# A change to a kernel

A Trainium2 kernel in Tile for eight cores. Each change is traced through the code before it is run; then its result is given, and at the end why.

## The inputs

From the reference program:

~~~python
kernel_name = 'mk_adj_resnorm_d2_adj_128_ea44a4'
_drawn_inputs = setup_float32
def setup_float32(seed: int = 0):
    np.random.seed(seed)
    _w = jnp.asarray
    def _rec_inputs():
        import jax
        import jax.numpy as jnp
        _gk = jax.random.key(0)
        x = -0.000929 + 1 * jax.random.normal(jax.random.fold_in(_gk, 1), (8192, 128), jnp.float32)
        _w = (1.0 + jnp.arange(8192, dtype=jnp.float32)) ** -0.5
        _w = _w / _w.mean()
        _pij = jnp.clip(0.000976562 * _w[:, None] * _w[None, :], 0.0, 1.0)
        _a = jax.random.uniform(jax.random.fold_in(_gk, 2), (8192, 8192)) < _pij
        _a = jnp.logical_or(_a, jnp.swapaxes(_a, -1, -2))
        _a = jnp.logical_or(_a, jnp.eye(8192, dtype=bool))
        _af = _a.astype(jnp.float32)
        _af = _af * jax.random.uniform(jax.random.fold_in(_gk, 3), (8192, 8192), jnp.float32, 0.05, 5.41998)
        adj = _af
        return x, adj
    x, adj = _rec_inputs()
    def _L0_gnn_setup():
        import jax, jax.numpy as jnp
        import numpy as np
        IN_F, OUT_F = (128, 128)
        R, LEV, N = (2, 2, 8192)
        JD = (R - 1) * LEV + 1
        key = jax.random.key(0)
        ks = jax.random.split(key, 7)
        x = jax.random.normal(ks[0], (N, IN_F), dtype=jnp.float32)
        d_list = jax.random.uniform(ks[1], (JD, N), dtype=jnp.float32)
        U = jax.random.normal(ks[2], (N, N), dtype=jnp.float32)
        Vt = jax.random.normal(ks[3], (N, N), dtype=jnp.float32)
        bound = float(np.sqrt(6.0 / (IN_F + OUT_F)))
        weight = jax.random.uniform(ks[4], (IN_F, OUT_F), dtype=jnp.float32, minval=-bound, maxval=bound)
        filt = jax.random.uniform(ks[5], (JD, N), dtype=jnp.float32, minval=0.9, maxval=1.1)
        bias = jnp.zeros((OUT_F,), dtype=jnp.float32)
        return {'x': x, 'd_list': d_list, 'U': U, 'Vt': Vt, 'weight': weight, 'filt': filt, 'bias': bias}
    _L0_gnn_all = _L0_gnn_setup()
    _L0_gnn_in = {k: v for k, v in _L0_gnn_all.items() if k in ('d_list', 'weight', 'filt', 'bias', )}
    del _L0_gnn_all
    def _L1_gnn_setup():
        import jax, jax.numpy as jnp
        import numpy as np
        N, E, D = (8192, 8192, 128)
        key = jax.random.key(0)
        k1, k2 = jax.random.split(key)
        X = jax.random.normal(k1, (N, D), dtype=jnp.float32)
        H = jax.random.uniform(k2, (N, E), dtype=jnp.float32)
        return {'X': X, 'H': H}
    _L1_gnn_all = _L1_gnn_setup()
    _L1_gnn_in = {k: v for k, v in _L1_gnn_all.items() if k in ()}
    del _L1_gnn_all
    return {
        "x": x,
        "adj": adj,
        "L0_gnn_d_list": _L0_gnn_in["d_list"],
        "L0_gnn_weight": _L0_gnn_in["weight"],
        "L0_gnn_filt": _L0_gnn_in["filt"],
        "L0_gnn_bias": _L0_gnn_in["bias"],
    }
def setup_float32(seed=0):
    import zlib
    import numpy as np
    out = dict(_drawn_inputs(seed))
    spreads = {'L0_gnn_bias': (0.0, 0.1)}
    factors = {}
    for name, (base, spread) in spreads.items():
        noise = np.random.default_rng([zlib.crc32(name.encode()), seed]).standard_normal(out[name].shape)
        drawn = base * np.exp(spread * noise) if base else spread * noise
        out[name] = jnp.asarray(drawn.astype(out[name].dtype))
    for name, factor in factors.items():
        out[name] = (out[name] * factor).astype(out[name].dtype)
    return out
def setup_inputs():
    return {k: jnp.asarray(v).astype(jnp.bfloat16) for k, v in setup_float32(0).items()}
~~~

## The kernel

This version passes the check below.

~~~python
import contextlib
import concourse.bass as bass
import concourse.tile as tile
from concourse import mybir
from concourse.replica_groups import get_cc_xor_peer_info
BF = mybir.dt.bfloat16
F32 = mybir.dt.float32
ALU = mybir.AluOpType
ACTF = mybir.ActivationFunctionType
GROUPS = [list(range(8))]
P = 128
KB = 1024
EPS = 1e-5
PEO = {mybir.EngineType.PE}
DVE_ACT = {mybir.EngineType.DVE, mybir.EngineType.Activation}
def input_shard_spec():
    ax = ("core_a", "core_b", "hbm")
    return {
        "L0_gnn_d_list": (None, ax),
        "L0_gnn_filt": (None, ax),
    }
def kernel(tc, ins, outs):
    nc = tc.nc
    x, adj = ins["x"], ins["adj"]
    dl, fl = ins["L0_gnn_d_list"], ins["L0_gnn_filt"]
    w, bias = ins["L0_gnn_weight"], ins["L0_gnn_bias"]
    out = outs[0]
    sync_dep = mybir.DependencyInfo(mybir.DependencyClass.Sync, mybir.DependencyReason.DATA)
    with (
        tc.sbuf_pool(name="big", bufs=1) as big,
        tc.sbuf_pool(name="small", bufs=1) as sm,
        tc.psum_pool(name="ps", bufs=1) as pp,
    ):
        at = [big.tile([P, 32, P, 2], BF, name=f"at{k}", offset=16 * KB * k) for k in range(8)]
        xt = big.tile([P, 32, 256], BF, name="xt", offset=128 * KB)
        NST = 5
        STG = 144 * KB
        z = [big.tile([P, 8, P], BF, name=f"z{k}", offset=164 * KB + 2 * KB * k) for k in range(8)]
        h = [big.tile([P, 4, 8, 130], BF, name=f"h{g}", offset=180 * KB + g * 8320) for g in range(2)]
        zl = [sm.tile([P, P], BF, name=f"zl{k}", tag="zl", bufs=2) for k in range(8)]
        hl = [sm.tile([P, 4, P], BF, name=f"hl{g}") for g in range(2)]
        yt = [sm.tile([P, P], BF, name=f"yt{k}") for k in range(2)]
        wt = sm.tile([P, P], BF, name="wt")
        ones = sm.tile([1, P], BF, name="ones")
        zeros = sm.tile([1, P], BF, name="zeros")
        sT = sm.tile([P, 8, 32], F32, name="sT")
        xb = sm.tile([P, 8, P], F32, name="xb")
        epst = sm.tile([P, 1], F32, name="epst")
        warm = sm.tile([P, 1], F32, name="warm")
        LATE = 112 * KB
        dd = big.tile([P, 3, 4, 64], BF, name="dd", offset=LATE)
        ff = big.tile([P, 3, 4, 64], BF, name="ff", offset=LATE + 1536)
        s3 = big.tile([P, 3, 256], F32, name="s3", offset=LATE + 3 * KB)
        s4 = big.tile([P, 256], F32, name="s4", offset=LATE + 6 * KB)
        bt = big.tile([1, P], BF, name="bt", offset=LATE + 7 * KB)
        bsb = big.tile([P, P], F32, name="bsb", offset=LATE + 8 * KB)
        xo = big.tile([P, 4, 256], BF, name="xo", offset=LATE + 9 * KB)
        xv = x[:, :].rearrange("(r m q e) f -> r q m (e f)", r=8, m=32, q=16, e=2)
        for r in range(8):
            nc.scalar.dma_start(out=xt[16 * r : 16 * r + 16, 0:16], in_=xv[r][:, 0:16])
        pid = nc.sync.partition_id()
        arow = adj[bass.ds(pid * 1024, 1024), :].rearrange("(c s q e) (d j) -> c e s d q j", c=4, s=4, q=32, e=2, d=4)
        acol = adj[:, bass.ds(pid * 1024, 1024)].rearrange("(r c p e) j -> c e p r j", r=8, c=4, p=P, e=2)
        ov = out[:, :].rearrange("(r c p e) f -> c p r (e f)", r=8, c=4, p=P, e=2)
        rows = []
        def throttle(d, q, n):
            if len(q) >= n:
                tc.add_manual_dep(d.ins, q[-n].ins.name, sync_dep, reason="throttle")
            q.append(d)
        def load_chunk(k):
            for c in range(4):
                n = 4 * k + c
                st = big.tile([P, 2048], BF, name=f"st{n}", offset=STG + 4 * KB * (n % NST))
                for d in (0, 2):
                    throttle(nc.sync.dma_start(out=st[32 * d : 32 * d + 64], in_=arow[k // 2, k % 2, c, d : d + 2]), rows, 4)
                nc.vector.transpose(
                    at[k][:].rearrange("p m i e -> p m (i e)").bitcast(F32)[:, :, 32 * c : 32 * c + 32],
                    st[:].bitcast(F32).rearrange("p (a m q) -> p m a q", a=2, q=16),
                )
        nc.gpsimd.memset(epst[:], EPS)
        nc.gpsimd.memset(dd[:], 0.0)
        nc.gpsimd.memset(ff[:], 0.0)
        nc.gpsimd.memset(ones[:], 1.0)
        nc.gpsimd.memset(zeros[:], 0.0)
        for g in range(2):
            nc.gpsimd.memset(h[g][:, :, :, 128:130], 1.0)
        load_chunk(0)
        for r in range(8):
            nc.sync.dma_start(out=xt[16 * r : 16 * r + 16, 16:32], in_=xv[r][:, 16:32])
        for c in range(4):
            for t, src in ((dd, dl), (ff, fl)):
                nc.gpsimd.dma_start(out=t[32 * c : 32 * c + 1], in_=src[:, :].rearrange("l (k a j) -> a l k j", k=4, a=4)[c].unsqueeze(0))
        nc.gpsimd.dma_start(out=wt[:], in_=w[:, :])
        nc.gpsimd.dma_start(out=bt[:], in_=bias[:].unsqueeze(0))
        nc.vector.tensor_tensor(s3[:], dd[:].rearrange("p l k j -> p l (k j)"), ff[:].rearrange("p l k j -> p l (k j)"), ALU.mult)
        nc.vector.tensor_tensor(s3[:], s3[:], dd[:].rearrange("p l k j -> p l (k j)"), ALU.mult)
        nc.vector.tensor_tensor(s4[:], s3[:, 0, :], s3[:, 1, :], ALU.add)
        nc.vector.tensor_tensor(s4[:], s4[:], s3[:, 2, :], ALU.add)
        nc.vector.transpose(sT[:].rearrange("p (c e) q -> p c e q", e=2), s4[:].rearrange("p (c q e) -> p c e q", c=4, e=2))
        ps2 = [pp.tile([P, 4, P], F32, name=f"ps2_{g}") for g in range(2)]
        py2 = pp.tile([P, 2, 512], F32, name="py2", tag="py", bufs=1)
        wps = pp.tile([P, 512], F32, name="wps", tag="pz", bufs=1)
        wsb = big.tile([P, P], BF, name="wsb", offset=LATE + 14 * KB)
        nc.vector.memset(wsb[:], 0.0)
        invs = [sm.tile([P, 2], F32, name=f"inv{g}") for g in range(4)]
        for t in invs:
            nc.gpsimd.memset(t[:], 0.0)
        ps3 = []
        def new_ps3(g):
            t = pp.tile([P, 2, 129], F32, name=f"ps3_{g}", tag=("py" if g == 3 else f"ps3_{g}"), bufs=1)
            nc.tensor.matmul(t[:].rearrange("p a b -> p (a b)"), zeros[:], zeros[:, 0:1].to_broadcast([1, 258]), start=True, stop=False, skip_group_check=True)
            ps3.append(t)
        def stage1(k, i):
            py = py2[:, k % 2, 0:P]
            for n in range(64):
                nc.tensor.matmul(
                    py[:, i : i + 64],
                    xt[:, n // 2, 128 * (n % 2) : 128 * (n % 2) + 128],
                    at[k][:, n // 2, i : i + 64, n % 2],
                    start=(n == 0),
                    stop=(n == 63),
                )
            if i:
                nc.scalar.copy(yt[k % 2][:], py)
        last_zl = [None]
        def zmat(k, cc):
            pz = pp.tile([P, P], F32, name=f"pz{k}", tag="pz", bufs=1)
            nc.tensor.matmul(pz[:], yt[k % 2][:], wt[:], start=True, stop=True)
            last_zl[0] = nc.scalar.activation(zl[k][:], pz[:], ACTF.Copy, scale=sT[:, k, 0:1])
            cc.remote_dma_broadcast_einops(z[k][:], zl[k][:], remote_sem=cc.sems[k], repeat="R (a q) f -> S (R q) a f", sizes={"q": 16})
            cc.wait_inc(cc.sems[k], 16, acquire=[z[k][:]])
        def unit2(i, kz):
            for a in range(8):
                nc.tensor.matmul(
                    ps2[i // 4][:, i % 4, :],
                    at[i][:, 8 * (kz // 2) + a, :, kz % 2],
                    z[kz][:, a, :],
                    start=False,
                    stop=(kz == 7 and a == 7),
                    skip_group_check=True,
                )
        nc.scalar.activation(warm[:], epst[:], ACTF.Sqrt)
        order = contextlib.ExitStack()
        order.enter_context(tc.manual_schedule(engines=PEO))
        with tc.collective(replica_groups=GROUPS, shared_outs=[t[:] for t in z], sems=8) as cc:
            for k in range(1, 7):
                load_chunk(k)
                if k == 2:
                    nc.sync.dma_start(out=xo[:], in_=x[bass.ds(pid * 1024, 1024), :].rearrange("(c p e) f -> p c (e f)", c=4, e=2))
            for g in range(3):
                new_ps3(g)
            for g in range(2):
                nc.tensor.matmul(ps2[g][:].rearrange("p a b -> p (a b)"), zeros[:], zeros[:, 0:1].to_broadcast([1, 512]), start=True, stop=False, skip_group_check=True)
            for i in range(16):
                nc.tensor.matmul(wps[:], wsb[:], at[0][:, 0:16, 0:32, 0], start=True, stop=True)
            todo = []
            def units(n):
                todo.sort(key=lambda t: (t[0] // 4, t[1], t[0]))
                for u in todo[:n]:
                    unit2(*u)
                del todo[:n]
            plan = [(0, 0, 0), (1, 1, 0), (0, 1, 3), (0, 1, 5), (0, 1, 2), (1, 1, 2), (2, 1, 2), (2, 1, 0)]
            for k in range(8):
                if k == 4:
                    load_chunk(7)
                if k:
                    todo += [(i, k - 1) for i in range(k)]
                stage1(k, 0)
                units(plan[k][0])
                stage1(k, 64)
                todo += [(k, j) for j in range(k)]
                units(plan[k][1])
                zmat(k, cc)
                units(plan[k][2])
                if k == 2:
                    pb = pp.tile([P, P], F32, name="pb", tag="pz", bufs=1)
                    nc.tensor.matmul(pb[:], ones[:], bt[:], start=True, stop=True)
                    nc.scalar.copy(bsb[:], pb[:])
                    nc.gpsimd.tensor_tensor(xb[:], xo[:].rearrange("p c (e f) -> p (c e) f", e=2), bsb[:].unsqueeze(1).to_broadcast([P, 8, P]), ALU.add)
            n0 = sum(1 for u in todo if u[0] < 4) + 8
            todo = todo[:n0] + [(i, 7) for i in range(4)] + todo[n0:] + [(i, 7) for i in range(4, 8)]
            for u in todo:
                unit2(*u)
        soff = [144 * KB, 128 * KB] + [16 * KB * k for k in range(6)]
        slab = {}
        def load_slab(k, r0, nr, c0, nc_, off):
            t = big.tile([P, nr, nc_], BF, name=f"slab{k}_{r0}_{c0}", offset=off)
            d = nc.sync.dma_start(out=t[:], in_=acol[k // 2, k % 2][:, r0 : r0 + nr, c0 : c0 + nc_])
            throttle(d, rows, 4)
            for r in range(nr):
                for blk in range(c0 // 128, (c0 + nc_) // 128):
                    cl = 256 * (blk // 2) - c0 + blk % 2
                    slab[k, r0 + r, blk] = t[:, r, cl : cl + 255 : 2]
        for k in range(6):
            step = 1 if k < 2 else 2
            for r in range(0, 8, step):
                r = (r + 4) % 8 if k == 0 else r
                load_slab(k, r, step, 0, 1024, soff[k] + 2 * KB * r)
        for g in range(4):
            for k in (6, 7):
                step = 4 if (k, g) == (7, 3) else 8
                for r in range(0, 8, step):
                    load_slab(k, r, step, 256 * g, 256, soff[k] + 4 * KB * g + 512 * r)
        t1 = [big.tile([P, 4, P], F32, name=f"t1_{g}", offset=160 * KB + 2 * KB * g) for g in range(2)]
        h32 = [big.tile([P, 4, P], F32, name=f"h32_{g}", offset=LATE + 2 * KB * g) for g in range(2)]
        def ln(t, n, dst, nm):
            st6 = sm.tile([P, n, 6], F32, name=f"st6{nm}")
            mv = sm.tile([P, n, 2], F32, name=f"mv{nm}")
            rs = sm.tile([P, n], F32, name=f"rs{nm}")
            for q in range(n):
                nc.vector.bn_stats(st6[:, q, :], t[:, q, :])
            for q in range(n):
                nc.vector.bn_aggr(mv[:, q, :], st6[:, q, :])
            nc.scalar.activation(rs[:], mv[:, :, 1], ACTF.Sqrt, bias=epst[:, 0:1])
            nc.vector.reciprocal(rs[:], rs[:])
            for q in range(n):
                nc.vector.tensor_scalar(dst(q), t[:, q, :], mv[:, q, 0:1], rs[:, q : q + 1], ALU.subtract, ALU.mult)
            return mv, rs
        with tc.collective(replica_groups=GROUPS, shared_outs=[t[:, :, :, 0:128] for t in h], sems=2) as cc:
            for g in range(2):
                nc.vector.tensor_tensor(t1[g][:], ps2[g][:], xb[:, 4 * g : 4 * g + 4, :], ALU.add)
                mv, rs = ln(t1[g], 4, lambda q: hl[g][:, q, :], f"a{g}")
                cc.remote_dma_broadcast_einops(h[g][:, :, :, 0:128], hl[g][:], remote_sem=cc.sems[g], repeat="R p k f -> S p k R f")
                cc.wait_inc(cc.sems[g], 16, acquire=[h[g][:]])
                for q in range(4):
                    nc.gpsimd.tensor_scalar(h32[g][:, q, :], t1[g][:, q, :], mv[:, q, 0:1], rs[:, q : q + 1], ALU.subtract, ALU.mult)
        y = [big.tile([P, 2, P], F32, name=f"y{g}", offset=LATE + 8 * KB + KB * g) for g in range(4)]
        ob = [big.tile([P, 2, P], BF, name=f"ob{g}", offset=LATE + 12 * KB + 512 * g) for g in range(4)]
        og = [big.tile([P, 8, 256], BF, name=f"og{g}", offset=96 * KB + 4 * KB * g) for g in range(4)]
        with tc.collective(replica_groups=GROUPS, shared_outs=[t[:] for t in og], sems=4) as cc:
            def gather(g):
                for arm in tc.SwitchCoreId([mybir.EngineType.Pool]):
                    rank = arm.logical % 8
                    to = get_cc_xor_peer_info(arm.logical, rank, node_id_4=arm.node_id_4)
                    cc.remote_dma(
                        og[g][:, rank],
                        ob[g][:].rearrange("p a f -> p (a f)"),
                        remote_sem=cc.sems[g],
                        pid=to.peer_pid,
                        routing_id=to.peer_routing_id,
                        dma_engine_mask=to.peer_dma_mask,
                    )
                    if rank == 0:
                        n = sum(get_cc_xor_peer_info(arm.logical + r, r, node_id_4=arm.node_id_4).peer_dma_mask.bit_count() for r in range(8))
                        cc.wait_inc(cc.sems[g], n, acquire=[og[g][:]])
                nc.sync.dma_start(out=ov[g], in_=og[g][:], cond=pid == 0)
            new_ps3(3)
            def kt3(k, r, blks):
                for blk in blks:
                    nc.tensor.matmul(
                        ps3[blk // 2][:, blk % 2, :],
                        slab[k, r, blk],
                        h[k // 4][:, k % 4, r, 0:129],
                        start=False,
                        stop=(k == 7 and r == 7),
                        skip_group_check=True,
                    )
            for k in range(6):
                for r in range(8):
                    kt3(k, r, range(8))
            for g in range(4):
                for k in (6, 7):
                    for r in range(8):
                        kt3(k, r, (2 * g, 2 * g + 1))
            order.enter_context(tc.manual_schedule(engines=DVE_ACT))
            st6 = [sm.tile([P, 2, 6], F32, name=f"st6y{g}") for g in range(4)]
            mv = [sm.tile([P, 2, 2], F32, name=f"mvy{g}") for g in range(4)]
            rs = [sm.tile([P, 2], F32, name=f"rsy{g}") for g in range(4)]
            nm = [sm.tile([P, 2], F32, name=f"nmy{g}") for g in range(4)]
            fin = [sm.tile([P, 2], mybir.dt.int32, name=f"fin{g}") for g in range(4)]
            rec = [sm.tile([P, 2], F32, name=f"rec{g}") for g in range(4)]
            def degrees(g):
                nc.vector.reciprocal(rec[g][:], ps3[g][:, :, 128])
                nc.vector.tensor_scalar(fin[g][:], rec[g][:], 0.0, 0.0, ALU.mult, ALU.is_equal)
                nc.vector.copy_predicated(invs[g][:], fin[g][:], rec[g][:])
            degrees(0)
            for g in range(4):
                if g == 3:
                    degrees(3)
                for q in range(2):
                    nc.vector.scalar_tensor_tensor(
                        y[g][:, q, :], ps3[g][:, q, 0:128], invs[g][:, q : q + 1], h32[g // 2][:, 2 * (g % 2) + q, :], ALU.mult, ALU.add
                    )
                for q in range(2):
                    nc.vector.bn_stats(st6[g][:, q, :], y[g][:, q, :])
                for q in range(2):
                    nc.vector.bn_aggr(mv[g][:, q, :], st6[g][:, q, :])
                nc.scalar.activation(rs[g][:], mv[g][:, :, 1], ACTF.Sqrt, bias=epst[:, 0:1])
                if g < 2:
                    degrees(g + 1)
                nc.vector.reciprocal(rs[g][:], rs[g][:])
                nq = 1 if g == 3 else 2
                nc.vector.scalar_tensor_tensor(nm[g][:, 0:nq], mv[g][:, 0:nq, 0], -1.0, rs[g][:, 0:nq], ALU.mult, ALU.mult)
                for q in range(nq):
                    nc.scalar.activation(ob[g][:, q, :], y[g][:, q, :], ACTF.Identity, scale=rs[g][:, q : q + 1], bias=nm[g][:, q : q + 1])
                for q in range(nq, 2):
                    nc.vector.tensor_scalar(ob[g][:, q, :], y[g][:, q, :], mv[g][:, q, 0:1], rs[g][:, q : q + 1], ALU.subtract, ALU.mult)
                gather(g)
        order.close()
~~~

## The check

Each version is built for the chip and then run in the instruction-level simulator with its race detector on. The run must end, and the outputs must be finite and agree with the reference within bounds. A version can fail by a data race, a semaphore race, a deadlock, NaN or inf, wrong values, a read of memory that it has not written, or a refusal by the build. The simulator fills memory that was never written with NaN and refuses most reads of bytes that still belong to an earlier tile. Tile gives a tile its slot at its first write; tiles of one tag take their slots in the order in which the code first writes them, while other ready work may be reordered; a deadlock over slots is found when the kernel is built.

## Change 1, to the kernel above

~~~diff
--- before.py
+++ after.py
@@ -198,9 +198,8 @@
                 load_slab(k, r, step, 0, 1024, soff[k] + 2 * KB * r)
         for g in range(4):
             for k in (6, 7):
-                step = 4 if (k, g) == (7, 3) else 8
-                for r in range(0, 8, step):
-                    load_slab(k, r, step, 256 * g, 256, soff[k] + 4 * KB * g + 512 * r)
+                for r, n in ((0, 4), (4, 2), (6, 2)) if (k, g) == (7, 3) else ((0, 8),):
+                    load_slab(k, r, n, 256 * g, 256, soff[k] + 4 * KB * g + 512 * r)
         t1 = [big.tile([P, 4, P], F32, name=f"t1_{g}", offset=160 * KB + 2 * KB * g) for g in range(2)]
         h32 = [big.tile([P, 4, P], F32, name=f"h32_{g}", offset=LATE + 2 * KB * g) for g in range(2)]
         def ln(t, n, dst, nm):
@@ -266,7 +265,6 @@
             st6 = [sm.tile([P, 2, 6], F32, name=f"st6y{g}") for g in range(4)]
             mv = [sm.tile([P, 2, 2], F32, name=f"mvy{g}") for g in range(4)]
             rs = [sm.tile([P, 2], F32, name=f"rsy{g}") for g in range(4)]
-            nm = [sm.tile([P, 2], F32, name=f"nmy{g}") for g in range(4)]
             fin = [sm.tile([P, 2], mybir.dt.int32, name=f"fin{g}") for g in range(4)]
             rec = [sm.tile([P, 2], F32, name=f"rec{g}") for g in range(4)]
             def degrees(g):
@@ -285,15 +283,10 @@
                     nc.vector.bn_stats(st6[g][:, q, :], y[g][:, q, :])
                 for q in range(2):
                     nc.vector.bn_aggr(mv[g][:, q, :], st6[g][:, q, :])
-                nc.scalar.activation(rs[g][:], mv[g][:, :, 1], ACTF.Sqrt, bias=epst[:, 0:1])
+                nc.gpsimd.tensor_scalar(rs[g][:], mv[g][:, :, 1], EPS, -0.5, ALU.add, ALU.pow)
                 if g < 2:
                     degrees(g + 1)
-                nc.vector.reciprocal(rs[g][:], rs[g][:])
-                nq = 1 if g == 3 else 2
-                nc.vector.scalar_tensor_tensor(nm[g][:, 0:nq], mv[g][:, 0:nq, 0], -1.0, rs[g][:, 0:nq], ALU.mult, ALU.mult)
-                for q in range(nq):
-                    nc.scalar.activation(ob[g][:, q, :], y[g][:, q, :], ACTF.Identity, scale=rs[g][:, q : q + 1], bias=nm[g][:, q : q + 1])
-                for q in range(nq, 2):
+                for q in range(2):
                     nc.vector.tensor_scalar(ob[g][:, q, :], y[g][:, q, :], mv[g][:, q, 0:1], rs[g][:, q : q + 1], ALU.subtract, ALU.mult)
                 gather(g)
         order.close()
~~~

### Trace

1. The hunks in order.
 - Slab loads: for (k, g) = (7, 3) the pieces change from r 0–3 and 4–7 to r 0–3, 4–5 and 6–7. Every other pair keeps one piece of 8. The hunk touches tiles `slab7_*_768`, the `rows` throttle list and the sync queue.
 - `nm` (four [P, 2] F32 tiles) disappears.
 - `rs[g]` is now written by one `nc.gpsimd.tensor_scalar` (add EPS, pow -0.5). The ScalarE Sqrt and the VectorE reciprocal go.
 - The `nm` computation and the ScalarE Identity writes of `ob` go. VectorE `tensor_scalar` writes both q of `ob[g]` for every g.

2. Does the loop header parse as intended? `for r, n in ((0, 4), (4, 2), (6, 2)) if (k, g) == (7, 3) else ((0, 8),):` is a conditional expression that yields a tuple of pairs. For (6, 0) it gives the single pair (0, 8). For (7, 3) it gives three pairs. `n` becomes a name of `kernel`, but `load_chunk`, `stage1` and `gather` assign their own `n`, and `throttle`, `units` and `ln` take it as a parameter. No closure reads the outer one. `step` is still assigned in the `range(6)` loop, its only remaining reader.

3. Addresses: `soff` is [144, 128, 0, 16, 32, 48, 64, 80] KB, so `soff[7]` = 80 KB.
 - For g = 3 the base is 80 + 12 = 92 KB.
 - The piece r = 0, n = 4 takes 4·256·2 = 2048 bytes: 92–94 KB.
 - The piece r = 4, n = 2 starts at 92 KB + 512·4 = 94 KB and takes 1024 bytes.
 - The piece r = 6 starts at 95 KB and ends at 96 KB.
 - The first `og` begins at 96 KB, so nothing overlaps it.
 - For (6, 0): 64 KB, 8·512 = 4 KB, up to the next g at 68 KB. This is as before.

4. Does every key that `kt3` reads exist? `load_slab` fills `slab[k, r0 + r, blk]` for r < nr and blk 6, 7 when c0 = 768. The three pieces give r = 0..3, 4..5 and 6..7, all eight. For blk 7, `cl` = 768 - 768 + 1 = 1, and the slice 1:256:2 has 128 columns inside the 256-column row. The source `acol[3, 1][:, 4:6, 768:1024]` has shape [128, 2, 256], equal to the tile. The names `slab7_0_768`, `slab7_4_768` and `slab7_6_768` are distinct.

5. Throttle: one more DMA enters `rows`. `throttle(d, rows, 4)` makes each load depend on the load four places earlier. Every edge points back in program order, so the extra member closes no cycle. These tiles replace bytes of `at[5]`, whose readers are the `unit2(5, *)` and `stage1(5, *)` matmuls. Those come earlier in the manual PE order and do not need these slabs. The matmuls for (7, 3) read the tiles themselves, so the DMA completion is tracked per piece.

6. Is the Pool instruction legal for its memory? `mv[g]` and `rs[g]` come from `sm`, which is SBUF. PSUM stays out of it: `y` is produced by VectorE from `ps3`. Input `mv[g][:, :, 1]` is [P, 2] with step 2, and output `rs[g][:]` is [P, 2] F32. The scalars are immediates. The kernel already runs a two-op `nc.gpsimd.tensor_scalar` for `h32`, with subtract and mult.
 The new op is `ALU.pow`. The Trainium skill does not say which ALU ops GpSimd lacks, so the legality of pow there remains a residual risk rather than a shown fault.

7. Values: `bn_aggr` leaves mean at index 0 and variance at index 1, the index the removed Sqrt read. (var + 1e-5) ** -0.5 is the reciprocal of the old sqrt(var + eps). The variance is of 128 values of `y` = aggregate·inv + h32, where h32 is a normalised row. The base is positive because of EPS, so no NaN or inf arises from the power. For a column whose degree is zero, `invs` stays 0 and `y` is h32, again of useful variance.
 The Trainium skill gives loose accuracy for ScalarE's sqrt, so dropping it removes no needed precision.

8. `ob`: the old Identity gave y·rs + (-mean·rs). The new `tensor_scalar` gives (y - mean)·rs, the same expression. The pointer scalars `mv[g][:, q, 0:1]` and `rs[g][:, q : q + 1]` are both F32 and so share a dtype, as the Trainium skill's page on scalar operands requires of two pointer scalars. Trips: g = 0, q = 0 and 1 write `ob[0][:, 0]` and `ob[0][:, 1]`; g = 2 likewise; g = 3 likewise, where q = 1 already used this form. All 256 columns that `gather` sends are written.
 A search for `nm[` leaves none; `nm` in `ln` is that function's parameter.

9. Cross-engine order: VectorE writes `mv[g]`, Pool reads it and writes `rs[g]`, and VectorE reads `rs[g]`. VectorE's fixed order between them is `degrees(g + 1)` for g < 2, then the two `tensor_scalar`. The tile accesses give both waits. Does Pool need a wait between consecutive Pool instructions? The Trainium skill warns that Pool instructions do not order the Q7 cores against each other. Here each core reads and writes its own partitions, and its input comes from VectorE, not from a preceding Pool instruction, so the warning does not apply.

10. Can Pool now deadlock? Pool also runs `gather`: the arms of `tc.SwitchCoreId([mybir.EngineType.Pool])`, and on rank 0 `cc.wait_inc(cc.sems[g], n, ...)`.
 - Order on Pool, g = 0: rs(0), then gather(0), which needs `ob[0]`, which needs rs(0).
 - Middle, g = 1: rs(1) needs `mv[1]`, which VectorE produces after the `ob[0]` writes. It may stand before or after gather(0). If after, rank 0 stalls until all eight cores have sent block 0.
 - Those sends need each core's own rs(0) and `ob[0]`. No core's block 0 needs rank 0's rs(1), and the seven other ranks do not wait for these sends.
 - If rs(1) stands before gather(0), it waits for VectorE, which needs rs(0), matmuls and earlier results such as `h32`.
 - Last, g = 3: rs(3) follows `degrees(3)` and `bn_aggr`, all local, and gather(3) follows it.
 Does the readiness of `og` make a cycle? `og` at 96–112 KB lies on `at[6]`, released by matmuls that precede the whole third stage. rs(0) needs the second collective, and that collective does not need `og`. No order of these gives a cycle; rank 0 is merely slower.

11. Semaphores: `cc.sems[g]`, its count n and its one wait are unchanged, and the sends of group g still read `ob[g]`, now with VectorE as the only writer. The removed ScalarE instructions held no explicit increment or wait. With the third stage's ScalarE work gone, `DVE_ACT` has only VectorE instructions to order there, and no printed line asks ScalarE for one.

12. Space shrinks by the four `nm` tiles. The `big` offsets do not move. `rs[g]` keeps its name and size; only its first writer is another engine, and the write precedes both reads in the dependency chain.

13. Weighing: no race, missing write, count mismatch or cycle was found. The riskiest new access is the Pool write of `rs[g]` between two VectorE steps on a queue that also holds rank 0's `wait_inc`. It closes because gather(g) depends on `ob[g]` and not on any later rs. The leftover uncertainty is whether pow is accepted on Pool. The forecast is a pass.

Verdict before the run: it passes the check (chance of passing: 87 in 100).

### Result

The version was refused by the build.

~~~text
AssertionError: tensor_scalar on nc.gpsimd: op0=add and op1=pow must each be one of bypass, add, subtract, mult, max, min, is_equal, is_gt, is_ge, is_le, is_lt, the Pool engine's TENSOR_SCALAR op set (neuron-cc: NCC_IXCG966 "Instruction engine check failed (Pool)"; a bit-vector op pair is a Vector-engine-only form there, NCC_IBIR766). not_equal and the bit-vector ops run on nc.vector.tensor_scalar; divide, pow, mod and abs_max on neither engine's tensor_scalar
~~~

## Trying a fix

The message refuses a `tensor_scalar` on `nc.gpsimd` with op0=add and op1=pow: the second is outside the Pool engine's TENSOR_SCALAR op set. Only `nc.gpsimd.tensor_scalar(rs[g][:], mv[g][:, :, 1], EPS, -0.5, ALU.add, ALU.pow)` has that pair, and change 1 introduced it. Step 6 of the trace left this legality open. The message also bars pow from the Vector engine's `tensor_scalar`, so moving the line there would not help. The other `tensor_scalar` calls use subtract with mult or mult with is_equal and need no change. A repair has to supply 1/sqrt(var + EPS) in `rs[g]` by printed, accepted instructions: the ScalarE Sqrt with bias `epst`, then VectorE `reciprocal`, as `ln` does. The slab pieces, the removed `nm` and the VectorE writes of `ob` can stay.

~~~diff
--- before.py
+++ after.py
@@ -284,7 +284,8 @@
                 for q in range(2):
                     nc.vector.bn_aggr(mv[g][:, q, :], st6[g][:, q, :])
-                nc.gpsimd.tensor_scalar(rs[g][:], mv[g][:, :, 1], EPS, -0.5, ALU.add, ALU.pow)
+                nc.scalar.activation(rs[g][:], mv[g][:, :, 1], ACTF.Sqrt, bias=epst[:, 0:1])
                 if g < 2:
                     degrees(g + 1)
+                nc.vector.reciprocal(rs[g][:], rs[g][:])
                 for q in range(2):
                     nc.vector.tensor_scalar(ob[g][:, q, :], y[g][:, q, :], mv[g][:, q, 0:1], rs[g][:, q : q + 1], ALU.subtract, ALU.mult)
~~~

The refused op pair is gone, and both replacing instructions stood in the passing version with the same operands and order. `rs[g]` then holds the reciprocal root before the two `tensor_scalar` read it, and the tile accesses give the waits. The build stopped early, so the three pieces for (7, 3) are still untested: they end at 96 KB, where `og` begins, and add one DMA to `rows`. That leaves a small risk. Chance of passing: 94 in 100.

The patched version passed the check.

The run confirms that the Sqrt and reciprocal pair builds and gives values within the bounds, with the three slab pieces for (7, 3) in place; the patched version was not run on a chip. The patch cures the fault. It gives up the Pool computation of `rs[g]`, so ScalarE keeps one Sqrt per g, while VectorE alone still writes `ob`. No run tested the slab hunk alone.

## Why change 1 failed

The build holds both ops of a `tensor_scalar` on `nc.gpsimd` to a closed list while the instruction is being built, and pow is not on it. The rule comes from the message, which names no condition on operand memory, shape or dtype. Before the change the printed Pool `tensor_scalar` used only subtract and mult, and each inverse root came from a ScalarE Sqrt and a VectorE reciprocal.

The trace in hindsight. Step 6 went wrong. It noticed that pow was new on GpSimd, then closed with "a residual risk rather than a shown fault", and the forecast counted on acceptance. The kernel before the change nowhere uses pow. For `Rsqrt` the Trainium skill's ScalarE page points to VectorE's reciprocal and a `Sqrt` ACTIVATE. These were hints against pow, not proof; the list itself is known from the message.

Step 10 is also false where it says that rank 0 "stalls" and is "merely slower": `cc.wait_inc` by default executes nothing on Pool, and this core's later accesses of `og[g]` wait for the count. No printed `block_collective=True` changes that. Step 13 repeats the error when it speaks of a queue that "also holds rank 0's `wait_inc`": Pool's queue holds no such wait. Step 10's finding of no cycle still stands.

Step 7's values for the power were never computed, since the failing version was not built. The slab arithmetic of steps 3 and 4 holds, and the patched version ran with those pieces.

To carry over. When a change moves arithmetic to `nc.gpsimd.tensor_scalar`, check both ALU ops against that instruction's op set before tracing order or values; pow is accepted by `tensor_scalar` on neither Pool nor VectorE.
